# A change to a kernel

A Trainium2 kernel in raw Bass. Each change is traced through the code before it is run; then its result is given, and at the end why.

## The inputs

From the reference program:

~~~python
kernel_name = 'mk_flamingo_gated_d2_seqx_r4_9e6c19'
~~~

The reference program's inputs, by name, type and shape:

~~~text
x: float32 [4, 512, 256]
ctx_2048: float32 [4, 512, 512]
g_xattn: float32 [2]
g_ffn: float32 [2]
L0_xattn_w_qkv: float32 [768, 256]
L0_xattn_w_proj: float32 [256, 256]
L0_xattn_b_proj: float32 [256]
L0_ffn_Win: float32 [256, 64]
L0_ffn_bin_: float32 [64]
L0_ffn_W1: float32 [64, 16]
L0_ffn_b1: float32 [64, 16]
L0_ffn_W2: float32 [64, 16]
L0_ffn_b2: float32 [64]
L0_ffn_Wout: float32 [64, 256]
L0_ffn_bout: float32 [256]
L1_xattn_Wq: float32 [256, 1024]
L1_xattn_Wkv: float32 [512, 2048]
L1_xattn_null_kv: float32 [2, 64]
L1_xattn_Wout: float32 [1024, 256]
L1_xattn_ln_scale: float32 [256]
L1_xattn_ln_bias: float32 [256]
L1_ffn_Wg: float32 [256, 8]
L1_ffn_bg: float32 [8]
L1_ffn_W1: float32 [8, 256, 1024]
L1_ffn_W2: float32 [8, 1024, 256]
L1_ffn_W3: float32 [8, 256, 1024]
~~~

## The kernel

This version passes the check below. Parts that the changes do not touch are left out, as marked.

~~~python
from contextlib import ExitStack
import concourse.bass as bass
from concourse import mybir
F32 = mybir.dt.float32
F32R = mybir.dt.float32r
U32 = mybir.dt.uint32
ALU = mybir.AluOpType
ACT = mybir.ActivationFunctionType
AX_X = mybir.AxisListType.X
P = 128
BANK = 512
LN_EPS = 1e-5
# ... lines 13 to 68 left out
        last = norm.apply(out[:, b * tiles + t, :], x[:, b * tiles + t, :], t)
    return last
def layer0(nc, s, g, bank, wide, dram):
    T, H, DH, N, D = s.TT, s.H, s.DH0, s.N, s.D
# ... lines 73 to 80 left out
    with ExitStack() as ctx:
# ... lines 82 to 260 left out
        for b in range(s.B + 1):
            before, now = b >= 1, b < s.B
            with nc.Block() as block:
# ... lines 264 to 348 left out
                def _(act):
                    def keep_keys(i):
                        act.wait_ge(tr_psum, b * NI + i + 1)
                        nc.scalar.activation(kT[:, :, i * P:(i + 1) * P],
                                             wide(item_banks(i)).rearrange("p (a n) -> p a n", a=PAIRS),
                                             ACT.Copy).then_inc(tr_act, 1)
                    if before:
                        act.wait_ge(oT_psum, 2 * b - 1)
                        nc.scalar.activation(oT[:, 0, :], bank(2), ACT.Copy).then_inc(oT_act, 1)
# ... lines 358 to 360 left out
                    if before:
                        act.wait_ge(xT2_psum, 2 * b - 1)
                        nc.scalar.activation(ffn_xT[:, 0, :], bank(2), ACT.Copy).then_inc(xT2_act, 1)
                    if now:
                        keep_keys(NCTX - 1)
                        act.wait_ge(xT_psum, 2 * b + 1)
                        nc.scalar.activation(xT[:, 0, :], bank(4), ACT.Copy).then_inc(xT_act, 1)
# ... lines 368 to 374 left out
                    if now:
                        for t in range(T):
                            act.wait_ge(v_psum, b * T + t + 1)
                            nc.scalar.activation(v_ones[:, NCTX + t, :, 0:DH],
                                                 projected(t)[1][:, 0:D].rearrange("p (h d) -> p h d", h=H),
                                                 ACT.Copy).then_inc(v_copied, 1)
# ... lines 381 to 469 left out
            COVER = 1
            STACK_AT = (3, 5)
            with nc.Block() as block:
                @block.tensor
                def _(pe):
# ... lines 475 to 539 left out
                    for quad in range(QUADS):
                        pe.wait_ge(rows_act, b * QUADS + quad + 1)
                        pe.wait_ge(rows_dve, b * QUADS + quad + 1)
                        for kt in range(KT):
                            first = 4 * kt + COVER
                            later = iter(range(first, min(first + 4, 8 * T)) if quad + 1 < QUADS else ())
# ... lines 546 to 568 left out
                def _(act):
                    def place_queries(quad, c):
                        act.wait_ge(q_psum, b * PAIRS + 2 * quad + c + 1)
                        for i in range(2):
                            rows = slice(i * ST, (i + 1) * ST)
                            last = nc.scalar.activation(qT[rows, quad % SLOTS, 2 * c + i, :], bank(7)[rows, :], ACT.Copy)
                        last.then_inc(q_ready, 1)
                    def place_max(quad):
                        act.wait_ge(negmaxT, b * QUADS + quad + 1)
                        for i in range(2):
                            row = i * ST + M_ROW
                            last = nc.scalar.activation(qT[row:row + 1, quad % SLOTS, i, :], bank(7)[32 * i:32 * i + 1, :],
                                                        ACT.Copy)
                        last.then_inc(rows_act, 1)
                    def copy_values(quad):
                        act.wait_ge(pv_done, b * QUADS * KT + (quad + 1) * KT)
                        if quad >= 1:
                            act.wait_ge(o_psum, b * QUADS + quad)
                        nc.scalar.activation(pv[:], bank(6), ACT.Copy).then_inc(pv_copied, 1)
                    for c in range(4):
                        place_queries(c // 2, c % 2)
                    place_max(0)
                    for quad in range(QUADS):
                        for u in range(2 * KT):
                            n = 2 * KT * quad + u
                            act.wait_ge(s_psum, b * UNITS + n + 1)
                            if n >= PT_RING:
                                act.wait_ge(pv_done, b * QUADS * KT + (n - PT_RING) // 2 + 1)
                            nc.scalar.activation(probs[:, n % PT_RING], wide(2 * (n % 2)), ACT.Exp,
                                                 scale=SCALE).then_inc(exp_done, 1)
                            if u % 2 and u // 2 in STACK_AT and quad + 2 < QUADS:
                                place_queries(quad + 2, STACK_AT.index(u // 2))
                        if quad + 1 < QUADS:
                            place_max(quad + 1)
                        copy_values(quad)
                @block.vector
                def _(dve):
                    def normalize(quad):
                        dve.wait_ge(o_psum, b * QUADS + quad + 1)
                        o = bank(7).rearrange("p (t j d) -> p t j d", t=T, j=4)
                        nc.vector.reciprocal(recip[:], o[:, :, :, DH])
                        dve.drain()
                        for t in range(T):
                            last = nc.vector.tensor_tensor(o_tok[:, t, 4 * quad:4 * quad + 4, :], o[:, t, :, 0:DH],
                                                           recip[:, t, :].unsqueeze(2).to_broadcast([P, 4, DH]), ALU.mult)
                        last.then_inc(o_ready, 1)
                    for quad in range(QUADS):
                        for n in range(8 * T * quad, 8 * T * (quad + 1)):
                            h, r = divmod(n, 2 * T)
                            t, half = divmod(r, 2)
                            dve.wait_ge(max_psum, b * MAXES + n + 1)
                            nc.vector.reduce_max(tile_max[:, t, h, half:half + 1], bank(max_bank(n)), AX_X).then_inc(max_read, 1)
                            if quad >= 2 and n == 8 * T * quad + 4 * T:
                                normalize(quad - 2)
                        dve.drain()
                        nc.vector.tensor_reduce(out=max_cols[:, :, 0:P:32].bitcast(F32R),
                                                in_=tile_max[:, :, 4 * quad:4 * quad + 4, :], axis=AX_X, op=ALU.max,
                                                negate=True).then_inc(negmax, 1)
                        dve.wait_ge(negmaxT, b * QUADS + quad + 1)
                        for i in range(2):
                            row = i * ST + M_ROW
                            last = nc.vector.tensor_copy(qT[row:row + 1, quad % SLOTS, 2 + i, :],
                                                         bank(7)[64 + 32 * i:64 + 32 * i + 1, :])
                        last.then_inc(rows_dve, 1)
                    if b + 1 < s.B:
                        norm_tokens(dve, b + 1)
                    normalize(QUADS - 2)
                    if b + 1 < s.B:
                        dve.wait_ge(ctx_ready, 16 * (b + 2))
                        for t in range(EARLY):
                            split_context(dve, b + 1, t)
                    normalize(QUADS - 1)
                if b + 1 < s.B:
                    @block.sync
                    def _(sp):
                        sp.dma_start(ctx_sb[:], dram["ctx"][b + 1].rearrange("(t p) n -> p t n", p=P)).then_inc(ctx_ready, 16)
                    @block.gpsimd
                    def _(pool):
                        for t in range(EARLY):
                            copy_high(pool, b + 1, t)
def layer1(nc, s, g, bank, dram):
    T, H, DH, N, D = s.TT, s.H, s.DH1, s.N, s.D
    PAIRS = H // 2
    KT = s.KT1
    SCALE = float(DH) ** -0.5
# ... lines 654 to 659 stand in the diff
            return ctx.enter_context(nc.sbuf_tensor("l1_" + name, shape, dt))
        def sem(name):
            return ctx.enter_context(nc.semaphore(name))
        wq = sb("wq", [P, s.DC, s.I1])
        wk = sb("wk", [P, s.CC, s.I1])
        wv = sb("wv", [P, s.CC, s.I1])
        wo = sb("wo", [P, PAIRS, D])
        null_k = sb("null_k", [P, DH])
        null_v = sb("null_v", [1, DH])
        w_null = sb("w_null", [P, s.DC, H])
        ln_scale = sb("ln_scale", [P, D])
        ln_bias = sb("ln_bias", [P, D])
        ctxT = sb("ctxT", [P, s.CC, s.M])
        xn = sb("xn", [P, T, D])
        xT = sb("xT", [P, s.DC, N])
        v_sb = sb("v_sb", [P, KT, s.I1])
        s_null = sb("s_null", [P, T, H])
        q1 = sb("q1", [P, 2, 2, N], F32R)
        q2 = sb("q2", [P, 2, 2, N], F32R)
        k1 = sb("k1", [P, 2, 2, s.M], F32R)
        k2 = sb("k2", [P, 2, 2, s.M], F32R)
        probs = sb("probs", [P, RING, N])
        null_p = sb("null_p", [1, 2, N])
        p_sum = sb("p_sum", [P, 2, N])
        ones = sb("ones", [P, DH])
        denom = sb("denom", [P, N])
        oT = sb("oT", [P, PAIRS, N])
        tile_max = sb("tile_max", [P, 2, T])
        max_tmp = sb("max_tmp", [P, 2, T])
        max_cols = sb("max_cols", [P, T, P])
        x_bias = sb("x_bias", [P, T, D])
        out_n = sb("out_n", [P, T, D])
        w_null_tmp = out_n[:].rearrange("p t (a k) -> p (t a) k", k=DH)
        stats = sb("stats", [P, T, 6])
        mv = sb("mv", [P, T, 2])
        work = sb("work", [P, 4, T])
        norm = Norm(nc, T, stats, mv, work)
        norm_out = Norm(nc, T, sb("out_stats", [P, T, 6]), sb("out_mv", [P, T, 2]), sb("out_work", [P, 4, T]))
        small_loaded = sem("l1_small_loaded")
        wv_loaded = [sem(f"l1_wv_loaded_{half}") for half in range(2)]
        wqk_loaded = sem("l1_wqk_loaded")
        wo_loaded = sem("l1_wo_loaded")
        filled = sem("l1_constants_filled")
        null_exp = sem("l1_null_exp")
        null_added = sem("l1_null_added")
        w_null_ready = sem("l1_w_null_ready")
        biases_ready = sem("l1_biases_ready")
        ctx_ready = sem("l1_ctx_ready")
        xn_ready = sem("l1_xn_ready")
        xT_psum = sem("l1_xT_psum")
        xT_act = sem("l1_xT_act")
        xT_dve = sem("l1_xT_dve")
        v_psum = sem("l1_v_psum")
        v_act = sem("l1_v_act")
        v_dve = sem("l1_v_dve")
        null_psum = sem("l1_null_psum")
        qk_psum = sem("l1_qk_psum")
        hi_done = sem("l1_hi_done")
        lo_done = sem("l1_lo_done")
        max_psum = sem("l1_max_psum")
        max_read = sem("l1_max_read")
        negmax = sem("l1_negmax")
        negmaxT = sem("l1_negmaxT")
        max_rows = sem("l1_max_rows")
        s_psum = sem("l1_s_psum")
        exp_done = sem("l1_exp_done")
        pv_done = sem("l1_pv_done")
        summed = sem("l1_summed")
        sums_psum = sem("l1_sums_psum")
        sums_read = sem("l1_sums_read")
        norm_done = sem("l1_norm_done")
        out_psum = sem("l1_out_psum")
        out_normed = sem("l1_out_normed")
        scaled = sem("l1_scaled")
        def tokens(b):
            return x_resid[:, b * T:(b + 1) * T, :]
        with nc.Block() as block:
            @block.sync
            def _(sp):
                sp.dma_start(ctxT[:], dram["ctxT"][0].rearrange("(c p) n -> p c n", p=P)).then_inc(ctx_ready, 16)
                for half in range(2):
                    sp.dma_start(wv[:, :, half * BANK:(half + 1) * BANK],
                                 dram["wkv"][:, s.I1 + half * BANK:s.I1 + (half + 1) * BANK]
                                 .rearrange("(c p) n -> p c n", p=P)).then_inc(wv_loaded[half], 16)
                sp.dma_start(wq[:], dram["wq"].rearrange("(c p) n -> p c n", p=P)).then_inc(wqk_loaded, 16)
                sp.dma_start(wk[:], dram["wkv"][:, 0:s.I1].rearrange("(c p) n -> p c n", p=P)).then_inc(wqk_loaded, 16)
                sp.dma_start(null_k[:], dram["null_kv"][0].partition_broadcast(P)).then_inc(small_loaded, 16)
                sp.dma_start(null_v[:], dram["null_kv"][1:2, :]).then_inc(small_loaded, 16)
                sp.dma_start(ln_scale[:], dram["ln_scale"].partition_broadcast(P)).then_inc(small_loaded, 16)
                sp.dma_start(ln_bias[:], dram["ln_bias"].partition_broadcast(P)).then_inc(small_loaded, 16)
                sp.dma_start(wo[:], dram["wo"].rearrange("(c p) n -> p c n", p=P)).then_inc(wo_loaded, 16)
                for b in range(1, s.B):
                    sp.wait_ge(qk_psum, b * PAIRS)
                    sp.dma_start(ctxT[:], dram["ctxT"][b].rearrange("(c p) n -> p c n", p=P)).then_inc(ctx_ready, 16)
            @block.tensor
            def _(pe):
                def project(g, i):
                    p = g % PAIRS
                    if i == 0 and g >= 1:
                        pe.wait_ge(lo_done, g)
                    if i < s.DC:
                        nc.tensor.matmul(bank(6), wq[:, i, p * P:(p + 1) * P], xT[:, i, :],
                                         start=(i == 0), stop=(i == s.DC - 1))
                    else:
                        c = i - s.DC
                        last = nc.tensor.matmul(bank(7), wk[:, c, p * P:(p + 1) * P], ctxT[:, c, :],
                                                start=(c == 0), stop=(c == s.CC - 1))
                        if c == s.CC - 1:
                            last.then_inc(qk_psum, 1)
                def max_scores(g, i):
                    j, t = divmod(i, T)
                    if i == 0:
                        pe.wait_ge(lo_done, g + 1)
                        if g >= 1:
                            pe.wait_ge(null_exp, g)
                    elif i == 1:
                        if g >= 2:
                            pe.wait_ge(sums_read, g - 1)
                    else:
                        pe.wait_ge(max_read, g * 2 * T + i - 1)
# ... lines 780 to 786 stand in the diff
                    for t in range(T):
                        last = nc.tensor.transpose(bank(2)[:, t * P:(t + 1) * P], max_cols[:, t, :], ident[:])
                    last.then_inc(negmaxT, 1)
                def scores(g, u):
                    kt, j = divmod(u, 2)
                    n = g * UNITS + u
                    if n >= 2:
# ... lines 794 to 802 stand in the diff
                    for j in range(2):
                        last = nc.tensor.matmul(bank(4 + g % 2)[j * DH:(j + 1) * DH, :], null_v[:], null_p[:, j, :], start=False,
                                                stop=False, tile_position=(0, j * DH), skip_group_check=True)
                    last.then_inc(pv_done, 1)
                def weigh_values(g, kt):
                    pe.wait_ge(exp_done, g * UNITS + 2 * kt + 2)
                    if kt == 0 and g >= 2:
                        pe.wait_ge(norm_done, g - 1)
                    for j in range(2):
                        h = 2 * (g % PAIRS) + j
                        last = nc.tensor.matmul(bank(4 + g % 2)[j * DH:(j + 1) * DH, :], v_sb[:, kt, h * DH:(h + 1) * DH],
                                                probs[:, (g * UNITS + 2 * kt + j) % RING, :], start=(kt == 0),
                                                stop=(kt == KT - 1), tile_position=(0, j * DH), skip_group_check=True)
                    last.then_inc(pv_done, 1)
                def sums(g):
                    pe.wait_ge(summed, g + 1)
                    if g % PAIRS == PAIRS - 1:
                        pe.wait_ge(sums_read, g)
                    else:
                        pe.wait_ge(max_read, (g + 2) * 2 * T)
                    for j in range(2):
                        last = nc.tensor.matmul(bank(3)[j * DH:(j + 1) * DH, :], ones[:], p_sum[:, j, :], start=True,
                                                stop=True, tile_position=(0, j * DH), skip_group_check=True)
                    last.then_inc(sums_psum, 1)
                def maxima_and_project(g, with_next):
                    products = iter(range(s.DC + s.CC) if with_next else ())
                    for i in range(2 * T):
                        max_scores(g, i)
                        if i % 2 == 0 and i < 2 * T - 2:
                            for c in products:
                                project(g + 1, c)
                                break
                    for c in products:
                        project(g + 1, c)
                        if c == s.DC + s.CC - 2:
                            break
                    transpose_max(g)
                    for c in products:
                        project(g + 1, c)
                def values(b, n):
                    kt, half = divmod(n, 2)
                    if n == 0:
                        pe.wait_ge(ctx_ready, 16 * (b + 1))
                    if b == 0 and n < 2:
                        pe.wait_ge(wv_loaded[n], 16)
                    if n < 2:
                        if b >= 1:
                            pe.wait_ge(exp_done, b * PAIRS * UNITS)
                    else:
                        pe.wait_ge(v_act if n % 2 else v_dve, b * KT + n // 2)
                    for c in range(s.CC):
                        last = nc.tensor.matmul(bank(n % 2), ctxT[:, c, kt * P:(kt + 1) * P],
                                                wv[:, c, half * BANK:(half + 1) * BANK],
                                                start=(c == 0), stop=(c == s.CC - 1))
                    last.then_inc(v_psum, 1)
                def transpose_tokens(b):
                    pe.wait_ge(xn_ready, (b + 1) * T)
                    if b >= 1:
                        pe.wait_ge(lo_done, b * PAIRS)
                    for c in range(s.DC):
                        for t in range(T):
                            last = nc.tensor.transpose(bank(6 + c)[:, t * P:(t + 1) * P],
                                                       xn[:, t, c * P:(c + 1) * P], ident[:])
                        last.then_inc(xT_psum, 1)
                def project_output(b):
                    if b == 0:
                        pe.wait_ge(wo_loaded, 16)
                    pe.wait_ge(norm_done, (b + 1) * PAIRS)
                    for t in range(T):
                        for p in range(PAIRS):
                            last = nc.tensor.matmul(bank(2 + t)[:, 0:D], oT[:, p, t * P:(t + 1) * P], wo[:, p, :],
                                                    start=(p == 0), stop=(p == PAIRS - 1))
                        last.then_inc(out_psum, 1)
                def null_scores():
                    for t in range(T):
                        for c in range(s.DC):
                            last = nc.tensor.matmul(bank(4)[:, t * H:(t + 1) * H], xT[:, c, t * P:(t + 1) * P],
                                                    w_null[:, c, :], start=(c == 0), stop=(c == s.DC - 1))
                    last.then_inc(null_psum, 1)
                for b in range(s.B + 1):
                    if b < s.B:
                        transpose_tokens(b)
                        early_values = 2
                        for n in range(early_values):
                            values(b, n)
                    if b >= 1:
                        sums(b * PAIRS - 1)
                    if b < s.B:
                        pe.wait_ge(xT_act, b + 1)
                        pe.wait_ge(xT_dve, b + 1)
                        if b == 0:
                            pe.wait_ge(wqk_loaded, 32)
                        for c in range(s.DC + s.CC):
                            project(b * PAIRS, c)
                    if b >= 1:
                        project_output(b - 1)
                    if b == s.B:
                        break
                    for n in range(early_values, 2 * KT):
                        values(b, n)
                    if b >= 1:
                        pe.wait_ge(out_normed, b * T)
                    else:
                        pe.wait_ge(w_null_ready, 1)
                        pe.wait_ge(filled, 1)
                        pe.wait_ge(small_loaded, 16 * 4)
                    null_scores()
                    maxima_and_project(b * PAIRS, True)
                    pe.wait_ge(v_act, (b + 1) * KT)
                    pe.wait_ge(v_dve, (b + 1) * KT)
                    for p in range(PAIRS):
                        g = b * PAIRS + p
                        for kt in range(KT):
                            for j in range(2):
                                scores(g, 2 * kt + j)
                            if kt == 0 and p >= 1:
                                sums(g - 1)
                            if kt >= 1:
                                weigh_values(g, kt - 1)
                        weigh_null(g)
                        weigh_values(g, KT - 1)
                        if p + 1 < PAIRS:
                            maxima_and_project(g + 1, p + 2 < PAIRS)
            @block.scalar
            def _(act):
                def high_parts(g):
                    q, k, i = bank(6), bank(7), g % 2
                    copies = 0
                    for j in range(2):
                        rows = slice(j * DH, (j + 1) * DH)
                        for dst, src in ((q1[0:DH, i, j, :], q), (q1[DH:P, i, j, :], q),
                                         (k1[rows, i, j, :], k)):
                            if copies == 0:
                                act.wait_ge(qk_psum, g + 1)
                            last = nc.scalar.activation(dst, src[rows, :], ACT.Copy)
                            copies += 1
                            if copies % 3 == 0:
                                last.then_inc(hi_done, 1)
                            yield
# ... lines 942 to 948 stand in the diff
                        act.wait_ge(null_added, g)
                        act.wait_ge(pv_done, (g - 1) * (KT + 1) + KT)
                    row = j * DH + NULL_COL
                    last = nc.scalar.activation(null_p[:, j, :], bank(2)[row:row + 1, :], ACT.Exp, scale=SCALE)
                    if j == 1:
                        last.then_inc(null_exp, 1)
                def keep_values(b, n):
                    act.wait_ge(v_psum, 2 * KT * b + n + 1)
                    if b >= 1:
                        act.wait_ge(pv_done, b * PAIRS * (KT + 1))
                    nc.scalar.activation(v_sb[:, n // 2, BANK:2 * BANK], bank(1), ACT.Copy).then_inc(v_act, 1)
                for b in range(s.B):
                    act.wait_ge(xT_psum, 2 * b + 1)
                    nc.scalar.activation(xT[:, 0, :], bank(6), ACT.Copy).then_inc(xT_act, 1)
                    keep_values(b, 1)
                    for _ in high_parts(b * PAIRS):
                        pass
                    for n in range(3, 2 * KT, 2):
                        keep_values(b, n)
                    place_max(b * PAIRS)
                    for p in range(PAIRS):
                        g = b * PAIRS + p
                        parts = high_parts(g + 1) if p + 1 < PAIRS else iter(())
                        for u in range(UNITS):
                            n = g * UNITS + u
                            act.wait_ge(s_psum, n + 1)
                            if n >= RING:
                                back_g, back_u = divmod(n - RING, UNITS)
                                back_kt = back_u // 2
                                act.wait_ge(pv_done, back_g * (KT + 1) + back_kt + 1 + (back_kt == KT - 1))
                                act.wait_ge(summed, back_g + 1)
                            nc.scalar.activation(probs[:, n % RING, :], bank(n % 2), ACT.Exp, scale=SCALE).then_inc(exp_done, 1)
                            if u == UNITS - 2:
                                for j in range(2):
                                    null_probs(g, j)
                            next(parts, None)
                        if p + 1 < PAIRS:
                            place_max(g + 1)
            @block.gpsimd
            def _(pool):
# ... lines 989 to 995 stand in the diff
                    for kt in range(1, KT):
                        pool.wait_ge(exp_done, g * UNITS + 2 * kt + 2)
                        if kt == KT - 1:
                            pool.wait_ge(null_exp, g + 1)
                            for j in range(2):
                                last = nc.gpsimd.tensor_tensor(p_sum[0:1, j, :], p_sum[0:1, j, :], null_p[:, j, :], ALU.add)
                            last.then_inc(null_added, 1)
                            pool.drain()
                        for j in range(2):
                            m = g * UNITS + 2 * kt + j
                            first = probs[:, (m - 2) % RING, :] if kt == 1 else p_sum[:, j, :]
                            last = nc.gpsimd.tensor_tensor(p_sum[:, j, :], first, probs[:, m % RING, :], ALU.add)
                        if kt == KT - 1:
                            last.then_inc(summed, 1)
                        pool.drain()
                def end_batch(b):
                    x_b = tokens(b)
                    if b == 0:
                        pool.wait_ge(biases_ready, 1)
                    for t in range(T):
                        nc.gpsimd.tensor_tensor(x_bias[:, t, :], x_b[:, t, :], ln_bias[:], ALU.add)
                    for t in range(T):
                        pool.wait_ge(out_normed, b * T + t + 1)
                        nc.gpsimd.tensor_tensor(out_n[:, t, :], out_n[:, t, :], ln_scale[:], ALU.mult).then_inc(scaled, 1)
                for b in range(s.B):
                    for p in range(PAIRS):
                        add_probs(b * PAIRS + p)
                    end_batch(b)
            @block.vector
            def _(dve):
                def split_low(g):
                    q, k, i = bank(6), bank(7), g % 2
                    for j in range(2):
                        dve.wait_ge(hi_done, 2 * g + j + 1)
                        rows, other = slice(j * DH, (j + 1) * DH), slice((1 - j) * DH, (2 - j) * DH)
                        nc.vector.tensor_copy(k2[0:DH, i, j, :], k[rows, :])
                        nc.vector.tensor_tensor(q2[0:DH, i, j, :], q[rows, :], q1[rows, i, j, :].bitcast(F32), ALU.subtract)
                        last = nc.vector.tensor_tensor(k1[other, i, j, :], k[rows, :], k1[rows, i, j, :].bitcast(F32), ALU.subtract)
                    last.then_inc(lo_done, 1)
                def maxima(g):
                    p = g % PAIRS
                    for i in range(2 * T):
                        j, t = divmod(i, T)
                        dve.wait_ge(max_psum, g * 2 * T + i + 1)
                        nc.vector.reduce_max(tile_max[:, j, t:t + 1], bank(2 + i % 2), AX_X).then_inc(max_read, 1)
                    dve.drain()
                    nc.vector.tensor_tensor(max_tmp[:], tile_max[:],
                                            s_null[:, :, 2 * p:2 * p + 2].rearrange("p t j -> p j t"), ALU.max)
                    dve.drain()
                    nc.vector.tensor_scalar(max_cols[:, :, 0:P:DH].bitcast(F32R), max_tmp[:].rearrange("p j t -> p t j"),
                                            -1.0, None, ALU.mult)
                    dve.drain()
                    nc.vector.tensor_tensor(max_cols[:, :, NULL_COL:P:DH], s_null[:, :, 2 * p:2 * p + 2],
                                            max_cols[:, :, 0:P:DH], ALU.add).then_inc(negmax, 1)
                def normalize(g):
                    dve.wait_ge(sums_psum, g + 1)
                    dve.drain()
                    nc.vector.reciprocal(denom[:], bank(3)).then_inc(sums_read, 1)
                    dve.drain()
                    nc.vector.tensor_tensor(oT[:, g % PAIRS, :], bank(4 + g % 2), denom[:], ALU.mult).then_inc(norm_done, 1)
                def norm_tokens(b):
                    x_b = tokens(b)
                    dve.drain()
                    norm.statistics(dve, lambda t: x_b[:, t, :], LN_EPS)
                    for t in range(T):
                        norm.apply(xn[:, t, :], x_b[:, t, :], t).then_inc(xn_ready, 1)
                def keep_values(b, n):
                    dve.wait_ge(v_psum, 2 * KT * b + n + 1)
                    if b >= 1:
                        dve.wait_ge(pv_done, b * PAIRS * (KT + 1))
                    nc.vector.tensor_copy(v_sb[:, n // 2, 0:BANK], bank(0)).then_inc(v_dve, 1)
                def norm_output(b):
                    dve.wait_ge(out_psum, (b + 1) * T)
                    dve.drain()
                    norm_out.statistics(dve, lambda t: bank(2 + t)[:, 0:D], LN_OUT_EPS)
                    for t in range(T):
                        norm_out.apply(out_n[:, t, :], bank(2 + t)[:, 0:D], t).then_inc(out_normed, 1)
                def add_output(b):
                    x_b = tokens(b)
                    for t in range(T):
                        dve.wait_ge(scaled, b * T + t + 1)
                        nc.vector.tensor_tensor(x_b[:, t, :], x_bias[:, t, :], out_n[:, t, :], ALU.add)
                def prepare_biases():
# ... lines 1079 to 1081 left out
                    dve.wait_ge(filled, 1)
# ... lines 1083 to 1133 left out
def experts(nc, s, g, bank, dram, out):
    T, D, E, N, B = s.T, s.D, s.E, s.N, s.B
    TB = s.TT
# ... lines 1137 to 1142 left out
    FT = s.FT
    PIECE = 2
# ... lines 1145 to 1150 left out
    RESULTS = TILES * ROWS
    y_dram = nc.dram_tensor("moe_y", [RESULTS + TOP * T * P, D], F32).ap()
    with ExitStack() as ctx:
# ... lines 1154 to 1164 left out
        before = sb("before", [P, E, E])
# ... lines 1166 to 1207 left out
        with ExitStack() as inner:
# ... lines 1209 to 1211 left out
            with nc.Block() as block:
# ... lines 1213 to 1250 left out
                def _(act):
                    for b in range(NB):
                        act.wait_ge(xT_psum, 2 * b + 1)
                        nc.scalar.activation(xT[:, 0, b * N:(b + 1) * N], bank(2 * (b % 2)), ACT.Copy).then_inc(xT_act, 1)
# ... lines 1255 to 1278 left out
            with nc.Block() as block:
# ... lines 1280 to 1359 left out
                def _(act):
# ... lines 1361 to 1363 left out
                    for t in range(T):
                        nc.scalar.activation(first_rows[:, t, 0:D], xn[:, t, 0:D], ACT.Copy,
# ... lines 1366 to 1405 left out
        with nc.Block() as block:
            @block.sync
            def _(sp):
                def load_weights(m):
# ... lines 1410 to 1412 left out
                    first = m * PIECE % FT
                    for dst, name in ((w13[:, m % W_SLOTS, 0:s.DC], "moe_w1"), (w13[:, m % W_SLOTS, s.DC:2 * s.DC], "moe_w3")):
                        sp.dma_start(dst, dram[name][bass.ds(e, 1), :, first * P:(first + PIECE) * P]
                                     .rearrange("o (c p) n -> p (o c) n", p=P)).then_inc(w_ready[m % W_SLOTS], 16)
                    sp.dma_start(w2[:, m % W_SLOTS], dram["moe_w2"][bass.ds(e, 1), first * P:(first + PIECE) * P, :]
# ... lines 1418 to 1483 left out
            def _(act):
                def round_weights(k):
# ... lines 1486 to 1488 left out
                    nc.scalar.activation(w13_hi[:, k % SPLITS], w13[:, slot_k, :, cols], ACT.Copy).then_inc(w13_rounded, 1)
                    nc.scalar.activation(w2_hi[:, k % SPLITS, :], w2[:, slot_k, row, :], ACT.Copy).then_inc(w2_rounded, 1)
                def round_rows(i):
                    act.wait_ge(xsT_psum, i + 1)
                    nc.scalar.activation(xs_hi[:, i % 2], bank(7).rearrange("p (c n) -> p c n", c=s.DC),
                                         ACT.Copy).then_inc(xs_rounded, 1)
                for t in range(T):
                    nc.scalar.activation(xn[:, t, 0:D], xn[:, t, 0:D], ACT.Copy,
# ... lines 1497 to 1500 left out
                for k in range(STEPS + 1):
# ... lines 1502 to 1505 left out
                    if k >= 1:
                        act.wait_ge(hid_raw, k)
                        nc.scalar.activation(hid_hi[:, (k - 1) % 3, :], hid[:, (k - 1) % 3, :], ACT.Copy).then_inc(hid_rounded, 1)
# ... lines 1509 to 1589 left out
        with nc.Block() as block:
            def block_rows(a, b):
                return a[:, b * TB:(b + 1) * TB, 0:D]
            def load_results(queue, k, b):
                first = RESULTS + (k * T + b * TB) * P
                queue.dma_start(block_rows(rows[k], b), y_dram[first:first + TB * P, :].rearrange("(t p) d -> p t d", p=P)
# ... lines 1596 to 1623 left out
        def bank(i):
            return psum[:, i * BANK:(i + 1) * BANK]
# ... lines 1626 to 1656 left out
~~~

## The check

Each version is built for the chip and then run in the instruction-level simulator with its race detector on. The run must end, and the outputs must be finite and agree with the reference within bounds. A version can fail by a data race, a semaphore race, a deadlock, NaN or inf, wrong values, a read of memory that it has not written, or a refusal by the build. The simulator fills memory that was never written with NaN and refuses most reads of bytes that still belong to an earlier tile. The race detector takes semaphore waits and drains, with what follows from them, as order. Queue order serves between TensorE's matmuls and transposes, except in the row-tile case below; on another engine it does not order a compute instruction's write after an earlier compute instruction's read, whatever the distance. It also counts as data races, when nothing orders them, two engines on one PSUM bank and 32-partition quadrant, reads included; two matmuls from different row tiles of one tiling mode into one bank and quadrant; and two Pool instructions in which different Q7 cores both read or both write the same 16 partitions, the cores being counted from each operand's start partition. A wait on an engine's compute instruction covers its earlier compute instructions. Most reads of SBUF or PSUM bytes last written under another tensor's name are refused, padding included.

## Change 1, to the kernel above

~~~diff
--- before.py
+++ after.py
@@ -654,6 +654,7 @@
     RING = 8
     UNITS = 2 * KT
     NULL_COL = DH // 2
+    LOW = DH + 32
     ident, x_resid, gates, routed = g["ident"], g["x"], g["gates"], g["routed"][:, :, 0:s.D]
     with ExitStack() as ctx:
         def sb(name, shape, dt=F32):
@@ -780,7 +781,7 @@
                     out = bank(2 + i % 2)
                     nc.tensor.matmul(out, q1[:, g % 2, j, t * P:(t + 1) * P], k1[:, g % 2, j, :],
                                      start=True, stop=False)
-                    nc.tensor.matmul(out, q2[0:DH, g % 2, j, t * P:(t + 1) * P], k2[0:DH, g % 2, j, :],
+                    nc.tensor.matmul(out, q2[0:LOW, g % 2, j, t * P:(t + 1) * P], k2[0:LOW, g % 2, j, :],
                                      start=False, stop=True).then_inc(max_psum, 1)
                 def transpose_max(g):
                     pe.wait_ge(negmax, g + 1)
@@ -794,9 +795,9 @@
                         pe.wait_ge(exp_done, n - 1)
                     if u == 0:
                         pe.wait_ge(max_rows, g + 1)
-                    first, second = k1[:, g % 2, j, kt * P:(kt + 1) * P], k2[0:DH + 1, g % 2, j, kt * P:(kt + 1) * P]
+                    first, second = k1[:, g % 2, j, kt * P:(kt + 1) * P], k2[0:LOW + 1, g % 2, j, kt * P:(kt + 1) * P]
                     nc.tensor.matmul(bank(n % 2), first, q1[:, g % 2, j, :], start=True, stop=False)
-                    nc.tensor.matmul(bank(n % 2), second, q2[0:DH + 1, g % 2, j, :],
+                    nc.tensor.matmul(bank(n % 2), second, q2[0:LOW + 1, g % 2, j, :],
                                      start=False, stop=True).then_inc(s_psum, 1)
                 def weigh_null(g):
                     pe.wait_ge(null_exp, g + 1)
@@ -942,7 +943,7 @@
                 def place_max(g):
                     act.wait_ge(negmaxT, g + 1)
                     for j in range(2):
-                        last = nc.scalar.activation(q2[DH:DH + 1, g % 2, j, :], bank(2)[j * DH:j * DH + 1, :], ACT.Copy)
+                        last = nc.scalar.activation(q2[LOW:LOW + 1, g % 2, j, :], bank(2)[j * DH:j * DH + 1, :], ACT.Copy)
                     last.then_inc(max_rows, 1)
                 def null_probs(g, j):
                     if j == 0 and g >= 1:
@@ -989,7 +990,10 @@
                 nc.gpsimd.memset(ones[:], 1.0)
                 nc.gpsimd.memset(max_cols[:], 0.0)
                 pool.drain()
-                nc.gpsimd.memset(k2[DH:DH + 1].bitcast(F32), 1.0).then_inc(filled, 1)
+                nc.gpsimd.memset(q2[DH:LOW].bitcast(F32), 0.0)
+                nc.gpsimd.memset(k2[DH:LOW].bitcast(F32), 0.0)
+                pool.drain()
+                nc.gpsimd.memset(k2[LOW:LOW + 1].bitcast(F32), 1.0).then_inc(filled, 1)
                 def add_probs(g):
                     if g >= 1:
                         pool.wait_ge(sums_psum, g)
~~~

### Trace

1. Hunks in order.
 - Hunk 1 adds `LOW = DH + 32`.
 - Hunk 2 widens the second matmul of `max_scores` from `[0:DH]` to `[0:LOW]` of q2 and k2. It writes bank 2 or 3 and increments `max_psum`.
 - Hunk 3 widens the second matmul of `scores` from `[0:DH + 1]` to `[0:LOW + 1]` of q2 and k2. It writes bank 0 or 1 and increments `s_psum`.
 - Hunk 4 moves the destination of `place_max` from q2 row DH to q2 row LOW. Its source is bank 2, and it increments `max_rows`.
 - Hunk 5 replaces the Pool memset of k2 row DH by zero memsets of q2 and k2 over `[DH:LOW]`, a drain, and a memset of k2 row LOW to 1.0. The last one increments `filled`.
 - No tensor is added and no shape changes, so there is no space question.

2. Numbers for `LOW`. `bank(3)[j * DH:(j + 1) * DH, :]` for j = 0, 1 feeds `nc.vector.reciprocal(denom[:], bank(3))` over all P = 128 partitions, and `q1[DH:P, i, j, :]` takes `src[rows, :]`, which has DH rows. So DH = 64 and LOW = 96. The zero band is partitions 64..95, the added row is partition 96, and the contraction sizes become 96 and 97. All are within the 128 partitions of `q2 = sb("q2", [P, 2, 2, N], F32R)` and `k2 = sb("k2", [P, 2, 2, s.M], F32R)`.

3. `max_scores`: who writes rows 64..95 before the read? The read is `q2[0:LOW, g % 2, j, t * P:(t + 1) * P]` against `k2[0:LOW, g % 2, j, :]`. Rows 0..63 come from `split_low`: `q2[0:DH, i, j, :]` and `k2[0:DH, i, j, :]`, covered at i = 0 by `pe.wait_ge(lo_done, g + 1)`. Rows 64..95 come only from the Pool memsets. They name both slots and both j, because `q2[DH:LOW]` and `k2[DH:LOW]` leave the later dimensions whole. At b = 0, PE runs `pe.wait_ge(filled, 1)` before `null_scores()` and then `maxima_and_project(0, True)`. The increment of `filled` sits on a memset issued after both zero memsets and after `pool.drain()`. That one wait therefore covers all three. Later pairs and batches follow it on PE. No NaN is read here.

4. Do those rows stay zero? The printed writers of q2 are `split_low` (0..63), the Pool memset (64..95) and `place_max` (row 96). Those of k2 are `split_low` (0..63), Pool rows 64..95, and Pool row 96. For g = 0, 1, 2 the slots are 0, 1, 0, and none of these writers touches 64..95 again. The added products are 0 × 0 over 32 rows, so the max scores keep their values. Row 96 is excluded from `[0:LOW]`, so the maximum is not taken over scores that already contain the shift.

5. `scores`: rows 0..96. For g = 0, u = 0, the wait `pe.wait_ge(max_rows, g + 1)` is for 1. `max_rows` is incremented by the second copy (j = 1) of `place_max(0)`, and that wait covers the earlier copy too. Row 96 of q2, j = 0 and 1, is then the negated maximum. Row 96 of k2 is 1.0, already ordered by `filled`. The result is first + low parts + 0 + (-max) × 1, the same sum as with row 64. Stationary and moving operands both start at partition 0 and both have 97 rows, so the contraction sizes agree.

6. Is row 96 of q2 overwritten while PE still reads it? A middle case is `place_max(2)`, which writes slot 0 last read by `scores(0, u)`. It waits for `negmaxT` at 3. PE adds that at the end of `transpose_max(2)`, which it issues in `maxima_and_project(2, ...)` after all scores of pairs 0 and 1. The Trainium skill (tensor engine page) says matmuls start and complete in program order, so this wait covers the reads of pair 0. Concurrently, `max_scores(g, i)` reads rows 0..95 only, so it shares no byte with a `place_max` write. Across batches the same wait grows with g. The last pair of a batch is followed by `place_max` of the next batch under its own `negmaxT` count.

7. Do the two matmuls of one group use conflicting row tiles? Formerly the maximum group mixed 128 rows and 64 rows. Now it mixes 128 and 96 starting at row 0. 96 rows need more than a 64-row tile, so the second matmul spans the full array like the first. For `scores`, 65 became 97, which likewise exceeded 64 before. No two distinct row tiles of one mode meet in the bank, and `start=True` then `start=False` into the same output is an ordinary accumulation.

8. Operand legality. The `place_max` destination is one partition at 96, a quadrant start. Its sources are bank 2 at partition 0 and 64, read by ScalarE, which may read PSUM. It writes F32R in SBUF through the tensor's own dtype. The memsets start at 64 with 32 partitions, and at 96 with one. Pool touches SBUF only. The value written through `.bitcast(F32)` is 0.0 or 1.0, which no reduction of mantissa changes. q2 gets this form for the first time, while k2 had it with 1.0. Both are operands of the same matmuls, so a builder that accepted it for k2 has nothing different to examine in q2.

9. Pool's Q7 cores, counted from the operand's start. `memset(ones[:])` and `memset(max_cols[:])` start at 0, so core 4 writes partitions 64..79 and core 5 writes 80..95. `q2[DH:LOW]` starts at 64, so core 0 writes 64..79 and core 1 writes 80..95. This would be a conflict of cores, but the retained `pool.drain()` stands between them. The q2 and k2 memsets have equal starts, hence the same core on the same partitions, and need nothing between. The second drain precedes `k2[LOW:LOW + 1]`, where core 0 writes partition 96.

10. What follows that last memset on Pool? The full-partition adds of `add_probs(0)` have core 6 on 96..111. The first waits `exp_done` at 2 * 1 + 2 = 4. Those exponentials wait `s_psum`, whose matmuls come after PE's `pe.wait_ge(filled, 1)`. The memset is therefore ordered before the add by semaphores alone. Nothing in that chain makes Pool wait before `filled`, so no cycle appears.

11. Writers at the start: DVE's `split_low(0)` writes rows 0..63 of q2 and k2, and Pool fills 64..95. The partitions are disjoint, so no byte is shared. ScalarE reaches row 96 of q2 only after `negmaxT`, and Pool never writes that row.

12. Stale row 64. Its old role as max row or ones row is gone in `place_max`, `scores` and the fill. The NULL rows come from `max_cols[:, :, NULL_COL:P:DH]`, columns 32 and 96, which transpose into bank 2 and are read by `null_probs` from bank 2, not from q2. Column 96 there is unrelated to `LOW`. Lines 1083 to 1133 are left out, and any use of q2 or k2 there cannot be judged.

13. Weighing. No fault was found. The riskiest new access is the read of q2 and k2 rows 64..95 by the first `max_scores`, closed by `pe.wait_ge(filled, 1)`. Next is the change of Q7 core on partitions 64..95, closed by the retained `pool.drain()`. The forecast is that the version passes, with a small remainder for a builder rule on the F32 memset of q2.

Verdict before the run: it passes the check (chance of passing: 91 in 100).

### Result

The version passed the check. It also gave the right result on a Trainium2 chip.

## Why change 1 passed

A near version failed with a data race:

~~~text
RaceCondition: Serialization hazard (Pool instruction with Q7 core 4 writing SBUF partitions 64-79 then Pool instruction with Q7 core 0 writing SBUF partitions 64-79): the earlier instruction is Pool instruction #110 and engine Pool is only synchronized with Pool instructions through #108 when the current instruction issues; two Q7 cores both reading, or both writing, the same 16 SBUF partitions at the same time can corrupt data and hang the Pool engine (seen on trn2 hardware). Make the Pool engine wait for the earlier instruction's completion before it issues the current one.
Earlier instruction:
[cut]
~~~

From that version to this one:

~~~diff
--- before.py
+++ after.py
@@ -990,4 +990,5 @@
                 nc.gpsimd.memset(ones[:], 1.0)
                 nc.gpsimd.memset(max_cols[:], 0.0)
+                pool.drain()
                 nc.gpsimd.memset(q2[DH:LOW].bitcast(F32), 0.0)
                 nc.gpsimd.memset(k2[DH:LOW].bitcast(F32), 0.0)
~~~

The change makes Pool write partitions 64..95 from start 64. `nc.gpsimd.memset(max_cols[:], 0.0)` starts at partition 0, so Q7 core 4 writes 64..79 and core 5 writes 80..95. `nc.gpsimd.memset(q2[DH:LOW].bitcast(F32), 0.0)` starts at partition 64, so cores 0 and 1 write those same partitions. That the cores count from the operand's start is a settled fact; that this pairing is a hazard is in the message. Different tensors do not help, since the partitions decide.

The `pool.drain()` between the two makes Pool finish the earlier memset first. The near version lacks exactly that line. Its message names core 4 then core 0 on 64..79, with Pool synchronized only through #108 and the earlier instruction being #110. Likely #110 is the `max_cols` memset and the later one the `q2` memset; the visible text names no line.

The values hold because the 32 added rows are zero in both slots of `q2` and `k2`. Row 96 takes the old role of row 64 in `place_max`, in the memset to 1.0 and in both `LOW + 1` operands. PE reads them only after `pe.wait_ge(filled, 1)`, whose increment sits on the last memset, behind a second drain.

The trace in hindsight. The forecast was right. Step 9 decided it: it counted cores 4 and 5 against cores 0 and 1 on partitions 64..95 and closed the conflict with the retained `pool.drain()`, which the near version's message confirms for core 4, core 0 and 64..79. Step 3 closed the other real risk, unwritten rows, by `pe.wait_ge(filled, 1)`.

The recounts stand: DH 64, LOW 96, contractions 96 and 97, first `exp_done` wait 4, null columns 32 and 96.

Step 8 rested partly on a guess, that the builder treats the F32 memset of `q2` as it does that of `k2`; the pass settles it. Step 12 left open the lines 1083 to 1133; the pass shows that nothing there breaks this version.

To carry over. When a Pool instruction is added whose operand starts at a partition other than its Pool neighbours', count the Q7 cores of each from its own start partition, across different tensors too, and find the drain or wait between any two in which different cores both read or both write the same 16 partitions.
